# A change to a kernel

A Trainium2 kernel in raw Bass. Each change is traced through the code before it is run; then its result is given, and at the end why.

## The inputs

The reference program's inputs, by name, type and shape:

~~~text
x: float32 [625, 512]
src: int32 [20625]
dst: int32 [20625]
edge_attr_128: float32 [20625, 128]
L0_gnn_We1: float32 [128, 512]
L0_gnn_be1: float32 [512]
L0_gnn_We2: float32 [512, 512]
L0_gnn_be2: float32 [512]
L0_gnn_Wn1: float32 [512, 512]
L0_gnn_bn1: float32 [512]
L0_gnn_Wn2: float32 [512, 512]
L0_gnn_bn2: float32 [512]
L1_gnn_W_init: float32 [512, 512]
L1_gnn_W_fwd: float32 [3, 512, 512]
L1_gnn_W_bwd: float32 [3, 512, 512]
L1_gnn_W_self: float32 [3, 512, 1536]
L2_gnn_W: float32 [512, 512]
L2_gnn_b: float32 [512]
L3_gnn_W1: float32 [512, 256]
L3_gnn_b1: float32 [256]
L3_gnn_W2: float32 [256, 128]
L3_gnn_b2: float32 [128]
L3_gnn_W3: float32 [128, 128]
L3_gnn_b3: float32 [128]
L3_gnn_W4: float32 [512, 512]
L3_gnn_b4: float32 [512]
~~~

## The kernel

This version passes the check below. Parts that the changes do not touch are left out, as marked.

~~~python
from contextlib import ExitStack
import concourse.bass as bass
from concourse import mybir
F32 = mybir.dt.float32
F32R = mybir.dt.float32r
BF16 = mybir.dt.bfloat16
F16 = mybir.dt.float16
I32 = mybir.dt.int32
ALU = mybir.AluOpType
ACT = mybir.ActivationFunctionType
AX = mybir.AxisListType.X
P = 128
N = 625
C = 5
NC = N // C
NP = N + 1
HALF = (314, 312)
F = 512
K = F // P
E = 20625
R = 128
EP = 125
ET = E // EP
PAIR = 2 * P
# ... lines 25 to 31 stand in the diff
HOT_RING = 3
AFTER = (((), (0,), (1, 2), (3, 4)), ((5, 6), (7,), (8, 9), (10,)), ((11, 12), (13,), (14, 15), (16,)),
         ((17, 18), (19,), (20, 21), (22,)), ((23, 24), (25,), (26, 27), ()), ((), (), (), ()))
REGION = 256
KEY_ONE, KEY_SHIFT, KEY_P = 127 << 10, 13, 7
LAYERS = 3
W1C, W2C, W3C = 256, 128, 128
UNITS = [("aggT", 5, 5), ("mlp1", 8, 16), ("adjT", 10, 11), ("mlp2", 5, 0), ("h1T", 5, 5), ("init", 15, 10),
         ("large", 1, 0), ("degrow", 4, 0), ("layer0", 31, 26), ("layer1", 31, 26), ("layer2", 21, 16),
         ("h2T", 5, 5), ("lin2", 5, 5), ("conv2", 5, 0), ("sumrow", 2, 2), ("h3T", 5, 5), ("lin_a", 5, 5),
         ("conv_a", 4, 8), ("lin_b", 5, 5), ("conv_b", 2, 4), ("lin_c", 5, 5), ("conv_c", 2, 4), ("last", 5, 0)]
WOVEN, OUT_AT, TURN_AT = [], [0] * C, [0] * C
_at = 0
# ... lines 45 to 60 left out
WEIGHT_TIMES = (0, 8)
NC_BYTES = C * F * 4
EPS = 1e-5
class Step:
# ... lines 65 to 69 left out
    def slot(self):
        return self.c % 2
    def count(self, per, add=0):
        if self.reg is None:
            return per * self.c + add
        return self.reg * (2 * per) + (per * self.c + add)
    def rounds(self, per):
        if self.reg is None:
            return per * (self.c // 2 + 1)
        return self.reg * per + per * (self.c // 2 + 1)
    def wait(self, eng, sem, per, add=0):
        if self.reg is not None or per * self.c + add > 0:
            eng.wait_ge(sem, self.count(per, add))
# ... lines 83 to 91 left out
def build(nc, a, out):
    with ExitStack() as ctx:
        def sem(name):
            return ctx.enter_context(nc.semaphore(name))
# ... lines 96 to 98 left out
        size = {F32: 4, F32R: 4, I32: 4, BF16: 2, F16: 2}
        class Region:
            def __init__(self, at):
                self.at = at
            def __call__(self, name, shape, dt):
                n = size[dt]
                for s in shape[1:]:
                    n *= s
                t = nc.alloc_sbuf_tensor_at(name, shape, dt, offset=self.at)
                self.at += (n + 31) // 32 * 32
                assert self.at <= end, (name, self.at, end)
                return t
        keep = Region(base)
# ... lines 112 to 116 left out
        large_any = keep("large_any", [1, 1], I32)
# ... lines 118 to 120 left out
        ident = keep("ident", [P, P], F32)
# ... lines 122 to 133 left out
        w_hi_at = keep.at
        w_hi = [keep(f"w_hi{i}", [P, K, F], F32R) for i in range(3)]
        w_raw = [Region(keep.at + i * K * F * 4)(f"w_raw{i}", [P, K, F], F32) for i in range(3)]
        w_lo = [keep(f"w_lo{i}", [P, K, F], F32R) for i in range(3)]
        edge = Region(keep.at)
        acc_agg = edge("acc_agg", [NC, C * F], F32)
        acc_adj = edge("acc_adj", [NC, C * NP], F32)
        h32 = edge("h32", [NC, C, F], F32)
        h32_at = edge.at - NC_BYTES
        main = Region(edge.at)
        we1_hi = main("we1_hi", [P, F], F32R)
        we1_raw = Region(main.at)("we1_raw", [P, F], F32)
        we1_lo = main("we1_lo", [P, F], F32R)
# ... lines 147 to 161 stand in the diff
        rT_lo = [loop(f"rT_lo{i}", [P, PAIR], F32R) for i in range(2)]
        s32 = loop("s32", [P, K, PAIR], F32)
        s_hi = [loop(f"s_hi{i}", [P, K, PAIR], F32R) for i in range(2)]
        s_lo = [loop(f"s_lo{i}", [P, K, PAIR], F32R) for i in range(2)]
        msg = [loop(f"msg{j}", [P, F], F32) for j in range(2)]
        m_hi = [loop(f"m_hi{i}", [P, 2, F], F32R) for i in range(2)]
        m_lo = [loop(f"m_lo{i}", [P, 2, F], F32R) for i in range(2)]
        oh_src = [loop(f"oh_src{i}", [P, 2, NC + 1], F32R) for i in range(2)]
        oh_srcb = [loop(f"oh_srcb{i}", [P, 2, NC + 1], BF16) for i in range(2)]
        oh_dst = [loop(f"oh_dst{i}", [P, 2, NP], BF16) for i in range(2)]
        pre = Region(main.at)
# ... lines 173 to 178 stand in the diff
        iota_hi = pre("iota_hi", [EP, TILES, 2], F16)
        keys = pre("keys", [EP, GROUPS], I32)
        key_no = pre("key_no", [EP, GROUPS], I32)
        region_no = pre("region_no", [P, GROUP, TILES], F16)
        tile_no = pre("tile_no", [P, TILES], F32)
        before = pre("before", [P, P], F32)
        ones32 = pre("ones32", [P, P], F32)
        counts32 = pre("counts32", [EP, C], F32)
        total_i = pre("total_i", [P, C], I32)
        chunks_i = pre("chunks_i", [P, C], I32)
        chunks_f = pre("chunks_f", [P, C], F32)
        upto = pre("upto", [P, C], F32)
        first = pre("first", [P, C], F32)
        first_tile = pre("first_tile", [P, C], F32)
        offset = pre("offset", [EP, C], F32)
        zeros5 = pre("zeros5", [P, C], F32)
        bucket_f = [pre(f"bucket_f{i}", [P, TILES], F32) for i in range(2)]
        late_sort, hot_at = Region(pre.at), Region(pre.at)
        zeros = pre("zeros", [EP, ET], F32)
        reach = pre("reach", [EP, C + 1, ET], F32)
        member = pre("member", [EP, C, ET], F32)
# ... lines 200 to 205 stand in the diff
        pos_hi = pre("pos_hi", [EP, ET], I32)
        hot_lo = [hot_at(f"hot_lo{i}", [EP, GROUP // 2, P, 2], F16) for i in range(HOT_RING)]
        hot_hi = [hot_at(f"hot_hi{i}", [EP, GROUP // 2, TILES, 2], F16) for i in range(HOT_RING)]
        marked = [hot_at(f"marked{i}", [EP, GROUP // 2, P, 2], F16) for i in range(HOT_RING)]
        tail_pre = Region(max(pre.at, hot_at.at, loop.at))
        folded = [tail_pre(f"folded{i}", [P, K, F], F32) for i in range(2)]
        assert tail_pre.at - 2 * K * F * 4 >= loop.at
        region_of = late_sort("region_of", [P, GROUP, TILES], F32)
        key = late_sort("key", [P, TILES], F32)
        key_p = late_sort("key_p", [P, TILES], I32)
        key_t = late_sort("key_t", [P, TILES], I32)
        number = [late_sort(f"number{i}", [P, TILES], F32) for i in range(3)]
        assert late_sort.at <= tail_pre.at - 2 * K * F * 4
        node = Region(keep.at)
        z_hi = [None, None]
        z_lo = [None, None]
# ... lines 222 to 231 left out
        share = Region(node.at)
# ... lines 233 to 238 left out
        z32 = node("z32", [P, 2, HALF[0]], F32)
        rdeg = [node("rdeg_in", [P, NP], F32), node("rdeg_out", [P, NP], F32)]
        diag = Region(node.at)("diag", [NC, 2, C, NC], F32)
        wstage = node("wstage", [P, K * F], F32)
        late = Region(keep.at)
        relu32 = late("relu32", [P, 2, HALF[0]], F32)
        g32 = late("g32", [NC, C, F], F32)
        deg_row = late("deg_row", [P, NP], F32)
        root_row = late("root_row", [P, NP], F32)
        dinv_row = late("dinv_row", [P, NP], F32)
        assert late.at <= h32_at
        acc3 = acc_adj[:, :].rearrange("p (c n) -> p c n", c=C)
# ... lines 251 to 258 stand in the diff
        res_ready = sem("res_ready")
        edge_weights_in, node_weights_in = sem("edge_weights_in"), sem("node_weights_in")
        weights_hi, weights_lo = sem("weights_hi"), sem("weights_lo")
        stage_in = [sem(f"stage_in{i}") for i in range(2)]
        fold_mm, fold_ev = sem("fold_mm"), sem("fold_ev")
        fold_st = [sem(f"fold_st{i}") for i in range(2)]
        sort_step, rank_mm, counts_ready = sem("sort_step"), sem("rank_mm"), sem("counts_ready")
# ... lines 266 to 271 stand in the diff
        rbf_in = [sem(f"rbf_in{i}") for i in range(2)]
        xg_in = [sem(f"xg_in{i}") for i in range(2)]
        rT_mm, rT_hi_ready, rT_lo_ready = sem("rT_mm"), sem("rT_hi_ready"), sem("rT_lo_ready")
        z1_mm, silu_ready, s_hi_ready, s_lo_ready = sem("z1_mm"), sem("silu_ready"), sem("s_hi_ready"), sem("s_lo_ready")
        feat_mm, seeded, msg_ready = sem("feat_mm"), sem("seeded"), sem("msg_ready")
        m_hi_ready, m_lo_ready = sem("m_hi_ready"), sem("m_lo_ready")
        hots_ready, oh_src_ready, scat_mm, flushed = sem("hots_ready"), sem("oh_src_ready"), sem("scat_mm"), sem("flushed")
        filled, freed, act_done = sem("filled"), sem("freed"), sem("act_done")
        wstage_in, w_split, pads_ready = sem("wstage_in"), sem("w_split"), sem("pads_ready")
        adj_split, adj_self = sem("adj_split"), sem("adj_self")
        peak_step = sem("peak_step")
        deg_step, deg_root, scaled = sem("deg_step"), sem("deg_root"), sem("scaled")
        rdeg_ready, scaled_x, rows_part = sem("rdeg_ready"), sem("scaled_x"), sem("rows_part")
        z_lo_ready, split_g = sem("z_lo_ready"), sem("split_g")
        bias2_in, bias4_in, out_saved = sem("bias2_in"), sem("bias4_in"), sem("out_saved")
        WEIGHTS = ((we2_hi, we2_lo, we2_raw), (we1_hi, we1_lo, we1_raw),
                   *((w_hi[i], w_lo[i], w_raw[i]) for i in range(3)))
        block = ctx.enter_context(nc.Block())
# ... lines 290 to 295 stand in the diff
            def save_product(m):
                sp.wait_ge(fold_ev, (m + 1) * K)
                sp.dma_start(fold_dram[m], folded[m % 2][:].rearrange("p k f -> p (k f)")).then_inc(fold_st[m % 2], 16)
# ... lines 299 to 304 stand in the diff
            sp.dma_start(we2_raw[:].rearrange("p k f -> p (k f)"), a["we2"]).then_inc(edge_weights_in, 16)
            sp.dma_start(we1_raw[:], a["we1"]).then_inc(edge_weights_in, 16)
            sp.dma_start(be1[:], a["be1"]).then_inc(small_in, 16)
            sp.dma_start(row_a[:], a["be2"].to_broadcast([P, F])).then_inc(small_in, 16)
            for m in range(3, FOLDS):
                sp.wait_ge(fold_mm, K * (m - 1))
                load_factors(m)
                save_product(m - 2)
                if m == 4:
                    sp.wait_ge(ln_act, 1 + C)
                    sp.dma_start(h_dram.rearrange("(c p) f -> p c f", p=NC), h32[:]).then_inc(h_saved, 16)
            for m in range(FOLDS - 2, FOLDS):
                save_product(m)
            sp.wait_ge(fold_mm, K * FOLDS)
            for i in range(3):
                sp.dma_start(w_raw[i][:].rearrange("p k f -> p (k f)"), a["nodew"][i]).then_inc(node_weights_in, 16)
            sp.dma_start(bn1[:], a["bn1"]).then_inc(late_small_in, 16)
            sp.dma_start(conv_bias[:], a["conv_bias"]).then_inc(late_small_in, 16)
            sp.dma_start(row_b[:], a["bn2"].to_broadcast([P, F])).then_inc(late_small_in, 16)
            sp.wait_ge(flushed, 2 * STEPS)
            for i in range(2):
                sp.wait_ge(fold_st[i], 16 * FOLDS // 2)
# ... lines 327 to 330 left out
            for j, source in enumerate(sources):
                if j == 0:
                    sp.wait_ge(filled, UNIT["aggT"] + 1)
                    sp.dma_start(row_a[:], a["b2"].to_broadcast([P, F])).then_inc(bias2_in, 16)
                if j:
                    sp.wait_ge(w_split, 2 * j)
                if j == 3 * LAYERS:
                    sp.wait_ge(adj_self, 3 * C + 1)
                sp.dma_start(wstage[:], source).then_inc(wstage_in, 16)
            sp.wait_ge(freed, UNIT["h1T"])
            sp.dma_start(row_b[:], a["b4"].to_broadcast([P, F])).then_inc(bias4_in, 16)
            out3 = out.rearrange("(c p) f -> c p f", p=NC)
            for c in range(C):
                sp.wait_ge(freed, UNIT["last"] + c + 1)
                sp.dma_start(out3[c], x_res[:, c]).then_inc(out_saved, 16)
            sp.wait_ge(out_saved, 16 * C)
        @block.gpsimd
        def _(pool):
            pool.memset(ones32[:], 1.0).then_inc(consts_ready, 1)
            pool.memset(zeros[:], 0.0).then_inc(consts_ready, 1)
            pool.memset(zeros5[:], 0.0).then_inc(consts_ready, 1)
            pool.memset(eps_col[:], EPS).then_inc(consts_ready, 1)
            pool.wait_ge(consts_ready, 1)
            pool.affine_select(out=before[:], in_=ones32[:], compare_op=ALU.is_gt, fill=0.0,
                               base=0, pattern=[[1, P]], channel_multiplier=-1).then_inc(consts_ready, 1)
            pool.iota(iota_lo[:], pattern=[[1, P], [0, 2]], base=0, channel_multiplier=0,
                      allow_small_or_imprecise_dtypes=True).then_inc(consts_ready, 1)
            pool.iota(iota_hi[:], pattern=[[1, TILES], [0, 2]], base=0, channel_multiplier=0,
                      allow_small_or_imprecise_dtypes=True).then_inc(consts_ready, 1)
            pool.iota(key_no[:], pattern=[[1 << KEY_P, GROUPS]], base=KEY_ONE, channel_multiplier=1).then_inc(consts_ready, 1)
# ... lines 361 to 366 stand in the diff
            pool.iota(iota_s[:], pattern=[[1, NC + 1]], base=0, channel_multiplier=0,
                      allow_small_or_imprecise_dtypes=True).then_inc(consts_ready, 1)
            pool.iota(iota_d[:], pattern=[[1, NP]], base=0, channel_multiplier=0,
                      allow_small_or_imprecise_dtypes=True).then_inc(consts_ready, 1)
            pool.wait_ge(consts_ready, 13)
            pool.affine_select(out=ident[:], in_=ident[:], compare_op=ALU.not_equal, fill=1.0,
                               base=0, pattern=[[-1, P]], channel_multiplier=1).then_inc(consts_ready, 1)
# ... lines 374 to 396 stand in the diff
                        xg[t.slot][:, j], None, h_dram,
                        bass.IndirectOffsetOnAxis(ap=node_picks[t.slot][:, j:j + 1], axis=0)).then_inc(xg_in[t.slot], 16)
            for c in range(2):
                pick_edges(Step(None, c))
            pool.wait_ge(picked, 2)
            gather_edges(Step(None, 0))
            gather_edges(Step(None, 1))
            pick_nodes(Step(None, 0))
            pool.wait_ge(picked, 3)
            gather_nodes(Step(None, 0))
            pick_edges(Step(None, 2))
            pool.wait_ge(picked, 4)
            gather_edges(Step(None, 2))
            def edge_step(t):
# ... lines 411 to 414 left out
                if within(1):
                    pick_nodes(t.at(1))
                    pool.wait_ge(picked, t.count(2, 6) if within(3) else t.c + STEPS + 2)
# ... lines 418 to 426 left out
            for c in range(C):
                pool.tensor_tensor(x_res[:, c], x_res[:, c], h32[:, c], op=ALU.add).then_inc(res_ready, 1)
            for c in range(C):
                pool.wait_ge(res_ready, c + 1)
                pool.tensor_tensor(x_res[:, c], x_res[:, c], row_b[0:NC], op=ALU.add).then_inc(res_ready, 1)
            pool.wait_ge(act_done, ACTS["adjT"] + 2 * C + 1)
            pool.tensor_tensor(adj_lo[0][:], acc3, adj_hi[0][:], op=ALU.subtract).then_inc(adj_split, 1)
            def add_loops():
                pool.wait_ge(filled, UNIT["layer2"] + 16)
                for c in range(C):
                    d = slice(c * NC, c * NC + NC)
                    pool.tensor_tensor(diag[:, 0, c], adj_hi[0][:, c, d], adj_lo[0][:, c, d],
                                       op=ALU.add).then_inc(adj_self, 1)
                pool.wait_ge(adj_self, C)
                pool.tensor_tensor(diag[:, 1], diag[:, 0], ident[0:NC, None, 0:NC].to_broadcast([NC, C, NC]),
                                   op=ALU.add).then_inc(adj_self, 1)
# ... lines 443 to 461 left out
        def _(act):
# ... lines 463 to 482 left out
            def product_out(m, u):
# ... lines 484 to 486 left out
                act.activation(folded[m % 2][:, u], ps[:, 1 + u], ACT.Copy).then_inc(fold_ev, 1)
# ... lines 488 to 496 left out
            def rows_hi(t):
                s = t.slot
                act.wait_ge(rT_mm, t.count(1, 1))
                t.wait(act, z1_mm, 2, -2)
                act.activation(rT_hi[s][:], ps[:, 0, 0:PAIR], ACT.Copy).then_inc(rT_hi_ready, 1)
            def silu(t):
                s = t.slot
                t.wait(act, s_lo_ready, 1)
                t.wait(act, s_hi_ready, 1)
                for u in range(K):
                    act.wait_ge(z1_mm, t.count(2, u // 2 + 1))
                    act.activation(s32[:, u], ps[:, 1 + u // 2, (u % 2) * PAIR:(u % 2) * PAIR + PAIR],
# ... lines 509 to 512 left out
            def message_hi(t, j):
                s = t.slot
# ... lines 515 to 517 left out
            def seed(j):
                act.activation(ps[:, 3 + j], row_a[:], ACT.Copy).then_inc(seeded, 1)
            def widen_hots(t):
                s = t.slot
# ... lines 522 to 524 left out
            act.wait_ge(small_in, 32)
# ... lines 526 to 547 left out
            def copy_units(stage_name, n, view, func=ACT.Copy):
                for i in range(n):
                    act.wait_ge(filled, UNIT[stage_name] + i + 1)
                    dst, src = view(i)
                    act.activation(dst, src, func).then_inc(act_done, 1)
            def bank(u):
                return ps[:, u % 8]
# ... lines 555 to 570 left out
            def adjT_hi(i):
                j, part = i // 2, i % 2
                cols = slice(0, 4 * NC) if part == 0 else slice(4 * NC, N)
                w = 4 * NC if part == 0 else NC
# ... lines 575 to 590 left out
            def weight_high(slot, j):
                act.wait_ge(wstage_in, 16 * j + 16)
                act.activation(w_hi[slot][:].rearrange("p k f -> p (k f)"), wstage[:], ACT.Copy).then_inc(w_split, 1)
            def layer(l, last):
                def count(n):
                    return l * LAYER_UNITS + (UNIT["layer0"] + n)
                for i in range(16):
                    if i in WEIGHT_TIMES:
                        slot = WEIGHT_TIMES.index(i)
                        weight_high(slot, l * 3 + slot)
# ... lines 601 to 607 left out
                out_and_turned(lambda n: count(16 + n), lambda n: ps[:, (16 + n) % 8])
# ... lines 609 to 649 left out
        def _(pe):
# ... lines 651 to 669 left out
            pe.wait_ge(counts_ready, 1)
            pe.matmul(ps[0:EP, 0, 0:C], before[0:EP, 0:EP], counts32[:], start=True, stop=True).then_inc(rank_mm, 1)
            pe.matmul(ps[:, 0, 8:8 + C], ones32[0:EP, :], counts32[:], start=True, stop=True).then_inc(rank_mm, 1)
            def place(i):
# ... lines 674 to 676 left out
                for j in range(min(GROUP, ET - i * GROUP)):
                    mm = pe.matmul(ps[:, 5 + j // 2, j % 2 * REGION:j % 2 * REGION + TILES],
# ... lines 679 to 681 left out
            def fold(m, u):
# ... lines 683 to 685 left out
                    pe.wait_ge(fold_ev, (m - 1) * K + u + 1)
                for k in range(K):
                    mm = pe.matmul(ps[:, 1 + u], stage[m % 2][:, 0, k, f], stage[m % 2][:, 1, k],
                                   start=k == 0, stop=k == K - 1)
                mm.then_inc(fold_mm, 1)
            pe.wait_ge(perm_zeroed, 1)
            for m in range(FOLDS):
                for u in range(K):
                    fold(m, u)
                    for i in AFTER[m][u]:
                        place(i)
            def turn_rows(t):
# ... lines 698 to 705 stand in the diff
                pe.wait_ge(rT_lo_ready, t.count(1, 1))
                t.wait(pe, silu_ready, K)
                for u in range(K):
                    f = slice(u * P, u * P + P)
                    mm = three(ps[:, 1 + u // 2, (u % 2) * PAIR:(u % 2) * PAIR + PAIR],
                               (we1_hi[:, f], we1_lo[:, f]), (rT_hi[s][:], rT_lo[s][:]), True, True)
                    if u % 2:
                        mm.then_inc(z1_mm, 1)
            def second_layer(t, j):
                s = t.slot
                e = slice(j * P, j * P + P)
                pe.wait_ge(s_hi_ready, t.count(1, 1))
                pe.wait_ge(s_lo_ready, t.count(1, 1))
                pe.wait_ge(seeded, t.count(2, j + 1))
                for k in range(K):
                    mm = onto(ps[:, 3 + j], (s_hi[s][:, k, e], s_lo[s][:, k, e]), (we2_hi[:, k], we2_lo[:, k]))
                mm.then_inc(feat_mm, 1)
            def scatter(t):
                s = t.slot
# ... lines 725 to 729 left out
                for j in range(2):
                    pe.matmul(ps[0:NC, 5], oh_src[s][:, j, 0:NC], m_hi[s][:, j], start=j == 0, stop=False)
                    mm = pe.matmul(ps[0:NC, 5], oh_src[s][:, j, 0:NC], m_lo[s][:, j], start=False, stop=j == 1)
                mm.then_inc(scat_mm, 1)
                t.wait(pe, flushed, 2)
                for j in range(2):
                    pe.matmul(ps[0:NC, 6], oh_srcb[s][:, j, 0:NC], oh_dst[s][:, j, 0:512], start=j == 0, stop=j == 1)
                for j in range(2):
                    mm = pe.matmul(ps[0:NC, 7, 0:NP - 512], oh_srcb[s][:, j, 0:NC], oh_dst[s][:, j, 512:NP],
# ... lines 739 to 758 left out
            def unit(u):
                if u >= 8:
                    pe.wait_ge(freed, u - 7)
                return ps[:, u % 8]
            def turn(stage_name, src, ready, *need):
                for c in range(C):
                    pe.wait_ge(ready, need[0] + c if len(need) == 1 else need[0])
                    b = unit(UNIT[stage_name] + c)
                    for k in range(K):
                        mm = pe.transpose(b[:, k * NC:k * NC + NC], src(c, k), ident[0:NC, 0:NC])
# ... lines 769 to 775 left out
            def linear(stage_name, slot, width, need, at=0, ks=range(K)):
                ks = list(ks)
                hi = w_hi[slot][:].rearrange("p k f -> p (k f)")
                lo = w_lo[slot][:].rearrange("p k f -> p (k f)")
# ... lines 780 to 804 left out
            for j in range(C):
                n = slice(j * NC, j * NC + NC)
                for part in range(2):
                    b = unit(UNIT["adjT"] + 2 * j + part)
                    for c in (range(4) if part == 0 else [4]):
                        at = c * NC if part == 0 else 0
                        mm = pe.transpose(b[0:NC, at:at + NC], acc3[:, c, n], ident[0:NC, 0:NC])
# ... lines 812 to 823 left out
            def out_and_turn(count, unit_of, out_chunk):
                for what, c, at in WOVEN:
# ... lines 826 to 829 left out
                    for part, src in enumerate((h_hi, h_lo)):
                        b = unit_of(at + part)
                        for k in range(K):
                            mm = pe.transpose(b[:, k * NC:k * NC + NC],
                                              src[:, c, k * P:k * P + P].bitcast(F32), ident[0:NC, 0:NC])
# ... lines 835 to 853 left out
            def layer(l, last):
                def count(n):
                    return l * LAYER_UNITS + (UNIT["layer0"] + n)
                def layer_unit(n):
                    pe.wait_ge(freed, count(n - 6 if n < 8 else n - 7))
                    return ps[:, n % 8]
# ... lines 860 to 953 left out
        def _(dve):
            def bank(u):
                return ps[:, u % 8]
# ... lines 957 to 972 left out
            dve.memset(ps[:, 5:8], 0.0).then_inc(perm_zeroed, 1)
# ... lines 974 to 977 left out
            dve.wait_ge(edges_in, 16)
            link(dve.tensor_copy(src_f[:], src_i[:]))
            for b in range(1, C):
                dve.tensor_scalar(reach[:, b], src_f[:], float(b * NC), None, ALU.is_ge).then_inc(rows_part, 1)
# ... lines 982 to 984 left out
            for b in range(C):
                dve.tensor_tensor_scan(rank[:, b], member[:, b], zeros[:], 0.0, ALU.add, ALU.add).then_inc(rows_part, 1)
            dve.wait_ge(rows_part, 2 * C + 3)
            dve.tensor_copy(counts32[:], rank[:, :, ET - 1]).then_inc(counts_ready, 1)
            dve.wait_ge(rank_mm, 2)
            link(dve.tensor_scalar(total_i[:], ps[:, 0, 8:8 + C], float(PAIR - 1), None, ALU.add))
            shift_by = PAIR.bit_length() - 1
            link(dve.tensor_scalar(chunks_i[:], total_i[:], shift_by, None, ALU.logical_shift_right))
            link(dve.tensor_copy(chunks_f[:], chunks_i[:]))
            link(dve.tensor_tensor_scan(upto[:], chunks_f[:], zeros5[:], 0.0, ALU.add, ALU.add))
            link(dve.tensor_tensor(first[:], upto[:], chunks_f[:], op=ALU.subtract))
            link(dve.scalar_tensor_tensor(out=offset[:], in0=first[0:EP], scalar=float(PAIR), in1=ps[0:EP, 0, 0:C],
                                          op0=ALU.mult, op1=ALU.add))
            for b in range(C):
                dve.scalar_tensor_tensor(out=rank[:, b], in0=rank[:, b], scalar=offset[:, b:b + 1],
                                         in1=member[:, b], op0=ALU.add, op1=ALU.mult).then_inc(rows_part, 1)
            dve.wait_ge(rows_part, 3 * C + 3)
            link(dve.tensor_reduce(pos_f[:], rank[:].rearrange("p b t -> p t b"), axis=AX, op=ALU.add))
            link(dve.tensor_scalar(pos_i[:], pos_f[:], -1.0, None, ALU.add))
            dve.tensor_scalar(pos_lo[:], pos_i[:], P - 1, None, ALU.bitwise_and).then_inc(rows_part, 1)
            dve.tensor_scalar(pos_hi[:], pos_i[:], P.bit_length() - 1, None, ALU.logical_shift_right).then_inc(rows_part, 1)
            dve.wait_ge(rows_part, 3 * C + 4)
            dve.tensor_copy(lo16[:, 0:ET], pos_lo[:]).then_inc(pos_ready, 1)
            dve.wait_ge(rows_part, 3 * C + 5)
            dve.tensor_copy(hi16[:, 0:ET], pos_hi[:]).then_inc(pos_ready, 1)
            dve.wait_ge(consts_ready, 8)
            dve.tensor_scalar(keys[:], key_no[:], KEY_SHIFT, None, ALU.logical_shift_left).then_inc(keys_ready, 1)
            def hots(i):
                r = i % HOT_RING
                if i >= HOT_RING:
                    dve.wait_ge(perm_mm, i - HOT_RING + 1)
                else:
                    dve.wait_ge(pos_ready, 2)
                for at, hot, iota, w, made in ((lo16, hot_lo, iota_lo, P, hots_lo_made),
                                               (hi16, hot_hi, iota_hi, TILES, hots_hi_made)):
                    pair = at[:, i * GROUP:i * GROUP + GROUP].rearrange("p (j u) -> p j u", u=2)
                    dve.tensor_tensor(hot[r][:], iota[:, None].to_broadcast([EP, GROUP // 2, w, 2]),
                                      pair[:, :, None].to_broadcast([EP, GROUP // 2, w, 2]),
                                      op=ALU.is_equal).then_inc(made, 1)
            def weights_low(start, end):
                for i in range(start, end):
                    high, low, raw = WEIGHTS[i]
                    dve.wait_ge(weights_hi, i + 1)
                    dve.tensor_tensor(low[:], raw[:], high[:], op=ALU.subtract).then_inc(weights_lo, 1)
            def bucket_tables():
                dve.wait_ge(consts_ready, 9)
                link(dve.tensor_scalar(first_tile[:], first[:], 2.0, None, ALU.mult))
                link(dve.tensor_scalar(bucket_f[0][:], tile_no[:], first_tile[:, 1:2], None, ALU.is_ge))
                for b in range(2, C):
                    link(dve.scalar_tensor_tensor(out=bucket_f[(b + 1) % 2][:], in0=tile_no[:], scalar=first_tile[:, b:b + 1],
                                                  in1=bucket_f[b % 2][:], op0=ALU.is_ge, op1=ALU.add))
                link(dve.memset(base2[:, :, 1], 0.0))
                link(dve.tensor_scalar(base2[:, :, 0], bucket_f[C % 2][:], float(NC), None, ALU.mult))
                link(dve.tensor_copy(bucket_row[:], bucket_f[C % 2][0:1, 0:TILES:2]))
            for m in range(FOLDS):
                for u in range(K):
                    for i in AFTER[m][u]:
                        hots(i)
                    if (m, u) == (1, 3):
                        dve.wait_ge(x_in, 16)
# ... lines 1045 to 1054 left out
            found = ps[:, 5:8].rearrange("p b (h w) -> p (b h) w", w=REGION)[:, :, 0:TILES]
            dve.scalar_tensor_tensor(out=region_of[:], in0=found, scalar=0.0, in1=region_no[:],
                                     op0=ALU.is_gt, op1=ALU.mult).then_inc(perm_out, 1)
            dve.tensor_reduce(key[:], found.rearrange("p g t -> p t g"), axis=AX, op=ALU.add).then_inc(perm_out, 1)
            dve.wait_ge(perm_out, 1)
            dve.tensor_reduce(number[0][:], region_of[:].rearrange("p g t -> p t g"), axis=AX, op=ALU.add).then_inc(perm_out, 1)
            dve.wait_ge(perm_out, 2)
            dve.tensor_scalar(key_p[:], key[:].bitcast(I32), KEY_SHIFT, P - 1,
                              ALU.logical_shift_right, ALU.bitwise_and).then_inc(perm_out, 1)
            dve.tensor_scalar(key_t[:], key[:].bitcast(I32), KEY_SHIFT + KEY_P, None,
                              ALU.logical_shift_right).then_inc(perm_out, 1)
            dve.wait_ge(perm_out, 5)
            dve.scalar_tensor_tensor(out=number[1][:], in0=key_t[:], scalar=float(GROUP), in1=number[0][:],
                                     op0=ALU.mult, op1=ALU.add).then_inc(perm_out, 1)
            dve.wait_ge(perm_out, 6)
# ... lines 1070 to 1077 stand in the diff
                dve.wait_ge(rT_hi_ready, t.count(1, 1))
# ... lines 1079 to 1087 stand in the diff
                dve.wait_ge(s_hi_ready, t.count(1, 1))
                t.wait(dve, feat_mm, 2, -2)
                dve.tensor_tensor(s_lo[s][:], s32[:], s_hi[s][:], op=ALU.subtract).then_inc(s_lo_ready, 1)
            def message(t, j):
                s = t.slot
                dve.wait_ge(feat_mm, t.count(2, j + 1))
                dve.wait_ge(xg_in[s], t.rounds(32))
                t.wait(dve, m_lo_ready, 2, j - 1)
                dve.tensor_tensor(msg[j][:], ps[:, 3 + j], xg[s][:, j], op=ALU.mult).then_inc(msg_ready, 1)
            def message_lo(t, j):
                s = t.slot
                dve.wait_ge(m_hi_ready, t.count(2, j + 1))
                dve.tensor_tensor(m_lo[s][:, j], msg[j][:], m_hi[s][:, j], op=ALU.subtract).then_inc(m_lo_ready, 1)
            def one_hots(t):
                s = t.slot
# ... lines 1103 to 1105 left out
                dve.tensor_tensor(oh_srcb[s][:], iota_s[:, None, :].to_broadcast([P, 2, NC + 1]),
                                  ends[s][:, :, 0:1].to_broadcast([P, 2, NC + 1]),
                                  op=ALU.is_equal).then_inc(hots_ready, 1)
                for j in range(2):
                    dve.tensor_scalar(oh_dst[s][:, j], iota_d[:], ends[s][:, j, 1:2], None,
                                      ALU.is_equal).then_inc(hots_ready, 1)
            def flush(t):
                b = dve.value_load(bucket_row[0:1, bass.ds(t.count(1), 1)], min_val=0, max_val=C - 1)
                agg = acc_agg[:, bass.ds(b * F, F)]
                adj = acc_adj[:, bass.ds(b * NP, NP)]
                dve.wait_ge(scat_mm, t.count(2, 1))
                t.wait(dve, flushed, 2, -1)
                dve.tensor_tensor(agg, ps[0:NC, 5], agg, op=ALU.add).then_inc(flushed, 1)
                dve.wait_ge(scat_mm, t.count(2, 2))
                t.wait(dve, flushed, 2)
                dve.tensor_tensor(adj, ps[0:NC, 6:8].rearrange("p b n -> p (b n)")[:, 0:NP], adj,
                                  op=ALU.add).then_inc(flushed, 1)
# ... lines 1123 to 1169 left out
            dve.tensor_reduce(part_col[:, 0], acc3, axis=AX, op=ALU.add).then_inc(deg_step, 1)
            for c in range(C):
                dve.wait_ge(filled, UNIT["mlp2"] + c + 1)
                dve.wait_ge(res_ready, 2 * C)
                dve.tensor_tensor(x_res[:, c], bank(UNIT["mlp2"] + c)[0:NC], x_res[:, c], op=ALU.add).then_inc(freed, 1)
# ... lines 1175 to 1178 left out
            dve.tensor_reduce(peaks[:], acc3, axis=AX, op=ALU.max).then_inc(peak_step, 1)
            dve.wait_ge(peak_step, 1)
            dve.tensor_reduce(peak[:], peaks[:], axis=AX, op=ALU.max).then_inc(peak_step, 1)
# ... lines 1182 to 1208 left out
            def layer(l, last):
                def count(n):
                    return l * LAYER_UNITS + (UNIT["layer0"] + n)
                def acts(n):
                    return l * LAYER_ACTS + (ACTS["layer0"] + n)
                def scale(i):
# ... lines 1215 to 1221 left out
                    dve.tensor_tensor(z32[:, i % 2, 0:w], ps[:, i % 8, 0:w], rdeg[d][:, cols], op=ALU.mult).then_inc(freed, 1)
# ... lines 1223 to 1236 left out
                if last:
                    dve.wait_ge(pads_ready, 4)
                    dve.tensor_reduce(part_col[:, 1], adj_hi[1][:], axis=AX, op=ALU.add).then_inc(deg_step, 1)
                    dve.tensor_reduce(part_col[:, 2], adj_lo[1][:], axis=AX, op=ALU.add).then_inc(deg_step, 1)
                    dve.wait_ge(deg_step, 3)
                    dve.tensor_scalar(deg_col[:, 0], part_col[:, 0], 1.0, None, ALU.add).then_inc(deg_step, 1)
                    dve.scalar_tensor_tensor(out=deg_col[:, 1], in0=part_col[:, 1], scalar=1.0, in1=part_col[:, 2],
                                             op0=ALU.add, op1=ALU.add).then_inc(deg_step, 1)
                    for c in range(C):
                        dve.wait_ge(filled, count(17 + c))
                        dve.scalar_tensor_tensor(out=x_res[:, c], in0=ps[0:NC, (16 + c) % 8], scalar=0.0,
                                                 in1=x_res[:, c], op0=ALU.max, op1=ALU.add).then_inc(freed, 1)
# ... lines 1249 to 1251 left out
                out_and_turned(lambda n: count(16 + n), lambda n: ps[:, (16 + n) % 8], lambda n: acts(16 + n))
# ... lines 1253 to 1260 left out
            for c in range(C):
                dve.wait_ge(filled, UNIT["lin2"] + c + 1)
                dve.tensor_tensor(g32[:, c], bank(UNIT["lin2"] + c)[0:NC], row_a[0:NC], op=ALU.add).then_inc(freed, 1)
# ... lines 1264 to 1268 left out
            for c in range(C):
# ... lines 1270 to 1274 left out
                dve.tensor_tensor(x_res[:, c], x_res[:, c], g32[:, c], op=ALU.add).then_inc(scaled_x, 1)
# ... lines 1276 to 1287 left out
            for c in range(C):
                dve.tensor_tensor(x_res[:, c], x_res[:, c], row_b[0:NC], op=ALU.add).then_inc(scaled_x, 1)
# ... lines 1290 to 1312 left out
            for c in range(C):
                dve.wait_ge(filled, UNIT["last"] + c + 1)
                dve.tensor_tensor(x_res[:, c], bank(UNIT["last"] + c)[0:NC], x_res[:, c], op=ALU.add).then_inc(freed, 1)
def kernel(**inputs):
    import numpy as np
    import concourse.bacc as bacc
    from concourse.bass_utils import run_bass_kernel_spmd
    def packed(w):
        return w.reshape(-1, P, w.shape[1]).transpose(1, 0, 2).reshape(P, -1)
    g = {name: np.asarray(v) for name, v in inputs.items()}
    w_self = g["L1_gnn_W_self"]
    fold_a, fold_b, selfw = [], [], []
    for l in range(LAYERS):
        t = w_self[l].T
        selfw.append(packed(t[0:F]))
        fold_a += [packed(g["L1_gnn_W_fwd"][l]), packed(g["L1_gnn_W_bwd"][l])]
        fold_b += [packed(t[F:2 * F]), packed(t[2 * F:3 * F])]
# ... lines 1330 to 1342 stand in the diff
        "bn1": g["L0_gnn_bn1"].reshape(K, P).T, "bn2": g["L0_gnn_bn2"].reshape(1, F),
        "fold_a": np.stack(fold_a), "fold_b": np.stack(fold_b), "selfw": np.stack(selfw),
        "lin2": packed(g["L2_gnn_W"].T), "b2": g["L2_gnn_b"].reshape(1, F),
        "conv_w": conv_w, "conv_bias": conv_bias,
        "lastw": packed(g["L3_gnn_W4"].T), "b4": g["L3_gnn_b4"].reshape(1, F),
    }
    nc = bacc.Bacc("TRN2", target_bir_lowering=False, num_devices=1)
    arrays, args = {}, {}
    for name, v in data.items():
        v = np.ascontiguousarray(v)
        arrays[f"in_{name}"] = v
        args[name] = nc.dram_tensor(f"in_{name}", v.shape, mybir.dt.from_np(v.dtype), kind="ExternalInput").ap()
    out = nc.dram_tensor("out_0", (N, F), F32, kind="ExternalOutput").ap()
# ... lines 1356 to 1358 left out
~~~

## The check

Each version is built for the chip and then run in the instruction-level simulator with its race detector on. The run must end, and the outputs must be finite and agree with the reference within bounds. A version can fail by a data race, a semaphore race, a deadlock, NaN or inf, wrong values, a read of memory that it has not written, or a refusal by the build. The simulator fills memory that was never written with NaN and refuses most reads of bytes that still belong to an earlier tile.

## Change 1, to the kernel above

~~~diff
--- before.py
+++ after.py
@@ -25,7 +25,6 @@
 STEPS = (E + C * (PAIR - 1)) // PAIR
 TILES = 2 * STEPS
 FOLDS = 6
-ER = R + 2
 GROUP = 6
 GROUPS = (ET + GROUP - 1) // GROUP
 ETP = GROUPS * GROUP
@@ -147,15 +146,16 @@
         we2_hi = main("we2_hi", [P, K, F], F32R)
         we2_raw = Region(main.at)("we2_raw", [P, K, F], F32)
         we2_lo = main("we2_lo", [P, K, F], F32R)
-        slot_edge = main("slot_edge", [P, TILES], I32)
+        slot_row = main("slot_row", [P, TILES, 2], I32)
         base2 = main("base2", [P, TILES, 2], F32)
         bucket_row = main("bucket_row", [1, STEPS], I32)
         iota_s = main("iota_s", [P, NC + 1], F32)
         iota_d = main("iota_d", [P, NP], F16)
         loop = Region(main.at)
-        edge_picks = [loop(f"edge_picks{i}", [P, 2], I32) for i in range(2)]
+        edge_picks = [loop(f"edge_picks{i}", [P, 2, 2], I32) for i in range(2)]
         node_picks = [loop(f"node_picks{i}", [P, 2], I32) for i in range(2)]
-        rbf = [loop(f"rbf{i}", [P, 2, ER], F32) for i in range(2)]
+        rbf = [loop(f"rbf{i}", [P, 2, R], F32) for i in range(2)]
+        end_ids = [loop(f"end_ids{i}", [P, 2, 2], I32) for i in range(2)]
         ends = [loop(f"ends{i}", [P, 2, 2], F32) for i in range(2)]
         xg = [loop(f"xg{i}", [P, 2, F], F32) for i in range(2)]
         rT_hi = [loop(f"rT_hi{i}", [P, PAIR], F32R) for i in range(2)]
@@ -173,6 +173,8 @@
         spare = Region(w_hi_at)
         stage = [r(f"stage{i}", [P, 2, K, F], F32) for i, r in enumerate((pre, spare))]
         assert spare.at <= keep.at
+        end_rows = pre("end_rows", [EP, ET, 2], I32)
+        no_end = pre("no_end", [1, 2], I32)
         lo16 = pre("lo16", [EP, ETP], F16)
         hi16 = pre("hi16", [EP, ETP], F16)
         iota_lo = pre("iota_lo", [EP, P, 2], F16)
@@ -200,6 +202,7 @@
         rank = pre("rank", [EP, C, ET], F32)
         pos_f = pre("pos_f", [EP, ET], F32)
         src_i = pre("src_i", [EP, ET], I32)
+        dst_i = pre("dst_i", [EP, ET], I32)
         src_f = pre("src_f", [EP, ET], F32)
         pos_i = pre("pos_i", [EP, ET], I32)
         pos_lo = pre("pos_lo", [EP, ET], I32)
@@ -251,8 +254,9 @@
         agg3 = acc_agg[:, :].rearrange("p (c n) -> p c n", c=C)
         ps = ctx.enter_context(nc.psum_tensor("ps", [P, 8, 512], F32))
         h_dram = nc.dram_tensor("h_dram", [N, F], F32, kind="Internal").ap()
+        ends_dram = nc.dram_tensor("ends_dram", [E + 1, 2], I32, kind="Internal").ap()
         fold_dram = nc.dram_tensor("fold_dram", [FOLDS, P, K * F], F32, kind="Internal").ap()
-        x_in, edges_in, small_in, h_saved = sem("x_in"), sem("edges_in"), sem("small_in"), sem("h_saved")
+        x_in, edges_in, dst_in, small_in, h_saved = sem("x_in"), sem("edges_in"), sem("dst_in"), sem("small_in"), sem("h_saved")
         late_small_in = sem("late_small_in")
         consts_ready = sem("consts_ready")
         ln_stats, ln_act, ln_coef = sem("ln_stats"), sem("ln_act"), sem("ln_coef")
@@ -266,6 +270,8 @@
         perm_zeroed, hots_lo_made, hots_hi_made, marks_made, perm_mm = (
             sem("perm_zeroed"), sem("hots_lo_made"), sem("hots_hi_made"), sem("marks_made"), sem("perm_mm"))
         perm_out, pos_ready, keys_ready = sem("perm_out"), sem("pos_ready"), sem("keys_ready")
+        ends_in = [sem(f"ends_in{i}") for i in range(2)]
+        ends_packed, ends_saved = sem("ends_packed"), sem("ends_saved")
         nodes_known = sem("nodes_known")
         table_ready, picked, picks_landed = sem("table_ready"), sem("picked"), sem("picks_landed")
         ends_ready = sem("ends_ready")
@@ -290,6 +296,7 @@
         @block.sync
         def _(sp):
             sp.dma_start(src_i[:], a["src"]).then_inc(edges_in, 16)
+            sp.dma_start(dst_i[:], a["dst"]).then_inc(dst_in, 16)
             def load_factors(m):
                 for part, w in enumerate((a["fold_a"], a["fold_b"])):
                     sp.dma_start(stage[m % 2][:, part].rearrange("p k f -> p (k f)"), w[m]).then_inc(stage_in[m % 2], 16)
@@ -299,6 +306,10 @@
             load_factors(0)
             load_factors(1)
             sp.dma_start(x_res[:], a["x"].rearrange("(c p) f -> p c f", p=NC)).then_inc(x_in, 16)
+            sp.wait_ge(ends_packed, 4)
+            sp.dma_start(ends_dram[0:1], no_end[:]).then_inc(ends_saved, 16)
+            sp.dma_start(ends_dram[1:].rearrange("(p t) w -> p (t w)", p=EP),
+                         end_rows[:].rearrange("p t w -> p (t w)")).then_inc(ends_saved, 16)
             sp.wait_ge(fold_mm, K)
             load_factors(2)
             save_product(0)
@@ -361,6 +372,13 @@
             pool.iota(tile_no[:], pattern=[[1, TILES]], base=0, channel_multiplier=0,
                       allow_small_or_imprecise_dtypes=True).then_inc(consts_ready, 1)
             pool.memset(ident[:], 0.0).then_inc(consts_ready, 1)
+            pool.wait_ge(counts_ready, 1)
+            pool.memset(no_end[:, 0:1], 1 << 20).then_inc(ends_packed, 1)
+            pool.memset(no_end[:, 1:2], 0).then_inc(ends_packed, 1)
+            pool.wait_ge(edges_in, 16)
+            pool.wait_ge(dst_in, 16)
+            pool.tensor_copy(end_rows[:, :, 0], src_i[:]).then_inc(ends_packed, 1)
+            pool.tensor_copy(end_rows[:, :, 1], dst_i[:]).then_inc(ends_packed, 1)
             pool.wait_ge(pos_ready, 2)
             pool.iota(region_no[:], pattern=[[1, GROUP], [0, TILES]], base=0, channel_multiplier=0,
                       allow_small_or_imprecise_dtypes=True).then_inc(consts_ready, 1)
@@ -374,23 +392,28 @@
             pool.memset(ones[:].bitcast(F32), 1.0).then_inc(consts_ready, 1)
             pool.memset(acc_agg[:], 0.0).then_inc(consts_ready, 1)
             pool.memset(acc_adj[:], 0.0).then_inc(consts_ready, 1)
-            pool.wait_ge(table_ready, 1)
+            pool.wait_ge(table_ready, 2)
             pool.wait_ge(fold_mm, K * (FOLDS - 1))
             pool.wait_ge(h_saved, 16)
+            pool.wait_ge(ends_saved, 32)
             def pick_edges(t):
                 t.wait(pool, rT_mm, 1, -1)
                 t.wait(pool, ends_ready, 1, -1)
-                pool.tensor_copy(edge_picks[t.slot][:], slot_edge[:, bass.ds(t.count(2), 2)]).then_inc(picked, 1)
+                pool.tensor_copy(edge_picks[t.slot][:], slot_row[:, bass.ds(t.count(2), 2)]).then_inc(picked, 1)
             def pick_nodes(t):
                 t.wait(pool, msg_ready, 2, -2)
-                pool.wait_ge(rbf_in[t.slot], t.rounds(32))
+                pool.wait_ge(ends_in[t.slot], t.rounds(32))
                 pool.sem_inc(nodes_known, 1)
-                pool.tensor_copy(node_picks[t.slot][:], rbf[t.slot][:, :, R + 1].bitcast(I32)).then_inc(picked, 1)
+                pool.tensor_copy(node_picks[t.slot][:], end_ids[t.slot][:, :, 1]).then_inc(picked, 1)
             def gather_edges(t):
                 for j in range(2):
                     pool.indirect_dma_start(
                         rbf[t.slot][:, j], None, a["edge"],
-                        bass.IndirectOffsetOnAxis(ap=edge_picks[t.slot][:, j:j + 1], axis=0)).then_inc(rbf_in[t.slot], 16)
+                        bass.IndirectOffsetOnAxis(ap=edge_picks[t.slot][:, j, 0:1], axis=0)).then_inc(rbf_in[t.slot], 16)
+                for j in range(2):
+                    pool.indirect_dma_start(
+                        end_ids[t.slot][:, j], None, ends_dram,
+                        bass.IndirectOffsetOnAxis(ap=edge_picks[t.slot][:, j, 1:2], axis=0)).then_inc(ends_in[t.slot], 16)
             def gather_nodes(t):
                 for j in range(2):
                     pool.indirect_dma_start(
@@ -698,8 +721,8 @@
                 s = t.slot
                 pe.wait_ge(rbf_in[s], t.rounds(32))
                 t.wait(pe, rT_lo_ready, 1)
-                pe.transpose(ps[:, 0, 0:P], rbf[s][:, 0, 0:R], ident[:])
-                pe.transpose(ps[:, 0, P:PAIR], rbf[s][:, 1, 0:R], ident[:]).then_inc(rT_mm, 1)
+                pe.transpose(ps[:, 0, 0:P], rbf[s][:, 0], ident[:])
+                pe.transpose(ps[:, 0, P:PAIR], rbf[s][:, 1], ident[:]).then_inc(rT_mm, 1)
             def first_layer(t):
                 s = t.slot
                 pe.wait_ge(rT_hi_ready, t.count(1, 1))
@@ -1070,8 +1093,9 @@
             dve.scalar_tensor_tensor(out=number[2][:], in0=key_p[:], scalar=float(ET), in1=number[1][:],
                                      op0=ALU.mult, op1=ALU.add).then_inc(perm_out, 1)
             dve.wait_ge(perm_out, 7)
-            dve.tensor_scalar(slot_edge[:], number[2][:], float(1 - GROUP * (KEY_ONE >> KEY_P)), 0.0,
-                              ALU.add, ALU.max).then_inc(table_ready, 1)
+            for part in range(2):
+                dve.tensor_scalar(slot_row[:, :, part], number[2][:], float(part - GROUP * (KEY_ONE >> KEY_P)), 0.0,
+                                  ALU.add, ALU.max).then_inc(table_ready, 1)
             dve.wait_ge(consts_ready, 17)
             def rows_lo(t):
                 s = t.slot
@@ -1079,9 +1103,9 @@
                 dve.tensor_tensor(rT_lo[s][:], ps[:, 0, 0:PAIR], rT_hi[s][:], op=ALU.subtract).then_inc(rT_lo_ready, 1)
             def edge_ends(t):
                 s = t.slot
-                dve.wait_ge(rbf_in[s], t.rounds(32))
+                dve.wait_ge(ends_in[s], t.rounds(32))
                 t.wait(dve, hots_ready, 3, -3)
-                dve.tensor_tensor(ends[s][:], rbf[s][:, :, R:ER].bitcast(I32), base2[:, bass.ds(t.count(2), 2)],
+                dve.tensor_tensor(ends[s][:], end_ids[s][:], base2[:, bass.ds(t.count(2), 2)],
                                   op=ALU.subtract).then_inc(ends_ready, 1)
             def silu_lo(t):
                 s = t.slot
@@ -1330,13 +1354,9 @@
     conv_w = np.concatenate([packed(g["L3_gnn_W1"]), packed(g["L3_gnn_W2"]), packed(g["L3_gnn_W3"])], axis=1)
     conv_w = np.concatenate([conv_w, np.zeros((P, K * F - conv_w.shape[1]), conv_w.dtype)], axis=1)
     conv_bias = np.concatenate([g["L3_gnn_b1"], g["L3_gnn_b2"], g["L3_gnn_b3"]]).reshape(4, P).T
-    edge_rows = np.zeros((E + 1, ER), np.float32)
-    edge_rows[0, R:R + 1].view(np.int32)[:] = 1 << 20
-    edge_rows[1:, 0:R] = g["edge_attr_128"]
-    edge_rows[1:, R] = g["src"].astype(np.int32).view(np.float32)
-    edge_rows[1:, R + 1] = g["dst"].astype(np.int32).view(np.float32)
     data = {
-        "x": g["x"], "src": g["src"].reshape(EP, ET), "edge": edge_rows,
+        "x": g["x"], "src": g["src"].reshape(EP, ET), "dst": g["dst"].reshape(EP, ET),
+        "edge": g["edge_attr_128"],
         "we1": g["L0_gnn_We1"], "be1": g["L0_gnn_be1"].reshape(K, P).T,
         "we2": packed(g["L0_gnn_We2"]), "be2": g["L0_gnn_be2"].reshape(1, F),
         "nodew": np.stack([packed(g["L0_gnn_Wn1"]), packed(g["L0_gnn_Wn2"]), packed(g["L1_gnn_W_init"].T)]),
~~~

### Trace

1. The hunks, in order.
 - ER goes.
 - `slot_edge` [P,TILES] becomes `slot_row` [P,TILES,2]; `edge_picks` becomes [P,2,2]; rbf narrows to 128 columns; `end_ids` is new.
 - pre gains `end_rows`, `no_end` and `dst_i`.
 - DRAM `ends_dram` and semaphores `dst_in`, `ends_in`, `ends_packed`, `ends_saved` are new.
 - SP loads dst and stores the ends table.
 - Pool packs that table, picks pairs and gathers ends.
 - PE transposes all of rbf; DVE writes two slot columns and reads `end_ids`.
 - The host sends edge attributes unpadded.

2. Constants: STEPS = 21900//256 = 85, TILES = 170, ET = 165, GROUPS = 28, ETP = 168.

3. Space. `slot_row` takes 1360 bytes (1376 padded) against 704, so main grows by 672. Loop is unchanged: rbf falls from 2×1056 to 2×1024, and `end_ids` adds 64. Loop ends 63680 bytes above main.at. Pre reaches about 25408 before `late_sort`, then 16000 more, or 41408. `tail_pre` therefore still starts at loop.at, and `late_sort` (8320 bytes) stays far below it. The absolute total cannot be formed; growth is 672 bytes.

4. Do the slot values stay right? `float(part - GROUP * (KEY_ONE >> KEY_P))` is part − 6096. Edge e gives e in column 0 and e+1 in column 1. An empty slot clamps to 0 in both: attribute row 0, finite, and ends row 0, `no_end`. That source is 1<<20, so source minus base matches none of 0..125 and the one-hot row is zero; destination 0 is a valid node. The extra message is finite times zero. Largest indices are 20624 in edge and 20625 in ends (E+1 rows). Values close.

5. Is `ends_dram` written before it is gathered? SP waits `ends_packed` 4, the sum of all four Pool increments, then issues two DMAs of 16 each. Pool waits `ends_saved` 32 before any gather, and the Trainium skill says a DMA has landed only at its full count. `table_ready` 2 covers both column writes. Ordered.

6. Ring reuse, slot 0. `pick_edges(2)` waits `rT_mm` 1 and `ends_ready` 1, so both gathers of step 0 have landed before `edge_picks[0]` changes. `gather_edges(2)` overwrites `end_ids[0]` after `ends_ready` 1 and after `picked` 4, which includes `pick_nodes(0)`. `rounds(32)` gives 32 for steps 0 and 1, then 64 for step 2; the round-two increments start only after the readers of round one have passed. A middle step, 40, has the same one-step-back waits through the register count. The last picks stop through `within`, as before; lines 411 to 414 are left out. No race here.

7. Could `end_rows` be overwritten while SP stores it? It sits at main.at + 16384..17704; in loop that is s32 (14592..18688). s32 is written by ACT after z1_mm, downstream of gathers that follow `ends_saved` 32. Closed.

8. Deadlock? Pool now waits `counts_ready` before `region_no`, and `counts_ready` needs only the source load and the early constants. SP waits `ends_packed` 4 after issuing src, dst and the first factors. The waits form no cycle in the printed lines.

9. New reads of `src_i` and `dst_i` on Pool: `pool.tensor_copy(end_rows[:, :, 0], src_i[:])` and the same for dst. Before the change, the printed reader of `src_i` was DVE. Do these bytes belong to anything else? `late_sort, hot_at = Region(pre.at), Region(pre.at)` precedes `zeros`, so the hot rings share this space. Offsets from that point: zeros 0..672, reach ..4640, member ..7968, rank ..11296, pos_f ..11968, src_i 11968..12640, dst_i 12640..13312. Rings: hot_lo 3×1536 = 0..4608, hot_hi 3×2048 = 4608..10752, marked 3×1536 = 10752..15360. So marked[0] is 10752..12288 and marked[1] is 12288..13824. src_i meets both; dst_i lies inside marked[1].

10. Who writes `marked`, and after what? The DVE `hots` loop writes only hot_lo and hot_hi. Pool's setup lines are all printed and write none of it. That leaves ACT, whose marking lines are left out but unchanged, so they cannot wait on `ends_packed`. Their evident inputs are `hots_lo_made` and `keys_ready`.

11. Does that chain include the Pool copies? `keys_ready` follows `dve.wait_ge(consts_ready, 8)`. Pool's counts are ones32 1, zeros 2, zeros5 3, eps 4, before 5, iota_lo 6, iota_hi 7, key_no 8, tile_no 9, ident 10. The copies come after all ten and raise only `ends_packed`. `hots(0)` waits `pos_ready` 2, raised by DVE itself. `pool.wait_ge(counts_ready, 1)` orders Pool after DVE, not DVE or ACT after Pool. `pool.wait_ge(pos_ready, 2)` follows the copies and points the same way.

12. Does SP close it? SP waits `ends_packed` 4 before `load_factors(2)`. But AFTER[0] places groups 0 to 4 during fold 0, which needs only factors 0. `save_product(0)` waits for ACT's fold-0 output, and `small_in` is posted behind that save, so ACT's `small_in` wait cannot precede fold 0. marked[0] and marked[1] can thus be written in fold 0 without passing SP's wait. dst itself is loaded by a DMA that only Pool and SP follow through `dst_in`: a late dst load could even land while marked[1] is in use.

13. Only a hidden ACT wait on `consts_ready` of 11 or more would close this, since `region_no` follows the copies in Pool order. The Trainium skill says a Pool instruction may start before other cores finish the previous one, so even that count would cover the copies only loosely.

14. Remaining places. PE takes rbf [P,128] as before in width. `ends` subtracts F32 base2 from I32 ids, the same dtypes as the bitcast form. Pool touches no PSUM in these lines. The memsets and copies carry ids below 2^24, safe in fp32.

15. Weighing: tables, gathers and ring waits hold. The printed lines show Pool reads of `src_i` and `dst_i`, and the load of dst, with no order before ACT's writes to marked[0] and marked[1] in the same bytes. In time the copies probably finish first, yet nothing printed orders them. The forecast is a data race in SBUF, with the unseen ACT waits as the remaining doubt.

Verdict before the run: it fails with a data race (chance of passing: 27 in 100).

### Result

The version failed with a data race.

~~~text
RaceCondition: Single-core race (core 0)
WRITE(marked0_169) without proper synchronization with prior op READ(src_i_157) which is Pool instruction #18, but this WRITE is only synchronized with Pool instructions through #13.
Prior Instruction I-315 :  PL TensorCopy wait:S[dst_in]>=16 out=[dt.int32@end_rows_129_set:[[330, 125], [2, 165]]] in=[dt.int32@src_i_157_set:[[165, 125], [1, 165]]]  update:S[ends_packed]++1
Current Instruction I-626 : ACT Activation wait:S[hots_lo_made]>=1 out=[dt.float16@marked0_169_set:[[768, 125], [1, 768]]] in=[dt.float16@hot_lo0_163_set:[[768, 125], [1, 768]], 0, dt.float32@keys_135_set:[[28, 125], [1, 1]], 0] func=ActivationFunctionType.Copy  update:S[marks_made]++1
~~~

## Trying a fix

Steps 9 to 12 found it: Pool #18's READ of `src_i` is unordered before ACT's WRITE of `marked0`, synchronized only through Pool #13. DVE must wait for `ends_packed` 4 before all hots, which carry the order through `hots_lo_made`. That covers `dst_i` and its load too.

~~~diff
--- before.py
+++ after.py
@@ -1032,4 +1032,5 @@
             dve.tensor_copy(hi16[:, 0:ET], pos_hi[:]).then_inc(pos_ready, 1)
             dve.wait_ge(consts_ready, 8)
+            dve.wait_ge(ends_packed, 4)
             dve.tensor_scalar(keys[:], key_no[:], KEY_SHIFT, None, ALU.logical_shift_left).then_inc(keys_ready, 1)
             def hots(i):
~~~

Four is the sum of both memsets and both copies, so no copy can be outstanding when DVE makes the first hot. ACT's write waits for `hots_lo_made` and inherits that order. Pool needs only `counts_ready`, which DVE raises earlier, and the two input loads, so no cycle appears. No bytes move. The remaining doubt is a second fault hidden behind the first, perhaps in the new gathers or the ends table, where the printed waits look complete. Chance of passing: 86 in 100.

The patched version passed the check.

The run confirms that `dve.wait_ge(ends_packed, 4)` removes the race and adds no deadlock; the patched version was not run on a chip. It cures the fault, for `src_i` and for the dst load and copy alike. It gives up the overlap of Pool's packing with DVE's key shift and first hots. The key shift itself does not need the wait, which could stand just before the first hots.

## Why change 1 failed

The rule, from the code and the message: a writer into shared bytes must follow the completion of every earlier reader. Pool's wait for `counts_ready` puts Pool after DVE, never ACT after Pool.

In the kernel before the change the only printed reader of `src_i` is DVE's `src_f` copy, ahead of `hots` in DVE's own chain.

A chip has the hazard too, since the Trainium skill's overview calls engines independent and unsynchronised access a real hazard; overwritten ids would enter `ends_dram`. Whether timing hits it is not run.

The trace in hindsight. The forecast was right, by the real cause. Steps 9 to 11 decided it: the recounted overlap and the one-way `counts_ready` wait. The offsets 63680 and 41408 and the constant 6096 recount correctly.

Step 13 is false in "would cover the copies only loosely": the page that the step cites has each core finish its share before its next instruction, and completion need all eight cores, so `region_no`'s completion would cover the copies.

Steps 10 and 13 rested on ACT lines left out. The message settles them for the first marking: it waits for `hots_lo_made` and reaches Pool only through #13.

Step 12's second hazard, `dst_i` under `marked[1]`, is not named by the message. The patched version still overlaps them, but its `ends_packed` wait covers the dst load and copy. For `marked[1]` this rests on ACT's marking lines, which are left out: that write must follow a wait that carries DVE's order, such as one on `hots_lo_made` or `keys_ready`, its own or an earlier one in ACT's order. Step 15's "probably finish first" is not run.

To carry over. When a change gives an aliased scratch buffer a new reader on another engine, find every buffer laid over its bytes and check that the later writer's wait chain includes that reader's completion, not merely that the reader waits for the writer's engine.
